# A change to a kernel

A Trainium2 kernel in raw Bass. Each change is traced through the code before it is run; then its result is given, and at the end why.

## The inputs

From the reference program:

~~~python
kernel_name = 'mk_xattn_ffn_d1_seqx_r4_0668e9'
~~~

The reference program's inputs, by name, type and shape:

~~~text
x: float32 [2, 1024, 256]
ctx_768: float32 [2, 77, 192]
L0_xattn_Wq: float32 [256, 512]
L0_xattn_Wk: float32 [192, 512]
L0_xattn_Wv: float32 [192, 512]
L0_xattn_Wo: float32 [512, 256]
L0_xattn_bo: float32 [256]
L0_ffn_w_gate: float32 [1024, 256]
L0_ffn_w_up: float32 [1024, 256]
L0_ffn_w_down: float32 [256, 1024]
~~~

## The kernel

This version passes the check below. Parts that the changes do not touch are left out, as marked.

~~~python
from contextlib import ExitStack
import concourse.bass as bass
from concourse import mybir
F32 = mybir.dt.float32
F32R = mybir.dt.float32r
F16 = mybir.dt.float16
BF16 = mybir.dt.bfloat16
ALU = mybir.AluOpType
ACT = mybir.ActivationFunctionType
AX_X = mybir.AxisListType.X
P = 128
B, S, D = 2, 1024, 256
CTX, DC = 77, 192
H, DH = 8, 64
INNER = H * DH
FF = 1024
PER_BATCH = S // P
TILES = B * PER_BATCH
KD = D // P
KC = 2
PC = DC // KC
HC = INNER // P
ROWS = H * CTX
HALF = ROWS // 2
PT = 5
PAD = PT * P
KF = FF // P
HF = FF // 2
LN_EPS = 1e-5
Q_EPS = 1e-5
SCALE = DH ** -0.5
QMAX = 127.0
F16_ZERO = 1536.0
MAGIC = float(2 ** 23 + 0x6600)
ROUND = float(3 * 2 ** 22)
XG = 4
NG = TILES // XG
WCH = 6
WC = 1024
TAIL = CTX - P // 2
WARM_UP = 7
SLOTS = 4
RING = 8
def build(nc, x, x_t, ctx_t, wq_t, wk, wv, wo, bo, wg_t, wu_t, wd_t, out):
    with ExitStack() as stack:
        def sb(name, shape, dt=F32):
            return stack.enter_context(nc.sbuf_tensor(name, shape, dt))
        def sem(name):
            return stack.enter_context(nc.semaphore(name))
        x_sb = sb("x_sb", [P, TILES, D])
        ctx_sb = sb("ctx_sb", [PC, KC, B * CTX])
        wq_sb = sb("wq_sb", [P, HC, D])
# ... lines 53 to 58 left out
        ident = sb("ident", [P, P])
        ident16 = sb("ident16", [P, P], F16)
        ones = sb("ones", [P, P])
        bias_row = sb("bias_row", [1, 32])
# ... lines 63 to 67 left out
        bw_hi = sb("bw_hi", [P, B, PT, D], F32R)
# ... lines 69 to 102 left out
        x_rounded = sb("x_rounded", [P, 2, D])
        xq_t = sb("xq_t", [P, 2, KD, P], BF16)
        g_relu = sb("g_relu", [P, 2, HF])
        g_sq = sb("g_sq", [P, 2, HF])
        h_sb = sb("h_sb", [P, 2, FF])
        h_least = sb("h_least", [P, TILES])
        h_unit_down = sb("h_unit_down", [P, TILES])
        h_amax = sb("h_amax", [P, 2])
        h_step = sb("h_step", [P, 2])
        h_mul = sb("h_mul", [P, 2])
        y_unit = sb("y_unit", [P, TILES])
        h_rounded = sb("h_rounded", [P, 2, FF])
        h_q = sb("h_q", [P, 2, FF], BF16)
        bank = [stack.enter_context(nc.psum_tensor(f"bank{n}", [P, 512], F32)) for n in range(8)]
        pt_ps = (bank[4][:, 0:3 * P], bank[5][:, 0:2 * P])
        PT_CUT = (slice(0, 3), slice(3, PT))
        ht_ps = bank[5][:, :].bitcast(F16)
        xq_ps = bank[6][:, 0:P].bitcast(F16)
        down_ps = (bank[7][:, 0:D], bank[4][:, 0:D])
        hq_t = w_sb[:, 0:2, :].rearrange("p c n -> p (c n)").bitcast(BF16).rearrange(
            "p (s k q) -> p s k q", s=SLOTS, k=KF)
        x_in = [sem(f"x_in{g}") for g in range(NG)]
        xt_in = [sem(f"xt_in{g}") for g in range(NG)]
        k_in, q_in, v_in, o_in = sem("k_in"), sem("q_in"), sem("v_in"), sem("o_in")
        w_in = [sem(f"w_in{n}") for n in range(3)]
        q_summed, q_meaned, q_centred = sem("q_summed"), sem("q_meaned"), sem("q_centred")
        ident_set, consts_set = sem("ident_set"), sem("consts_set")
        k_done, k_copied = sem("k_done"), sem("k_copied")
        v_done, v_copied, v_zeroed = sem("v_done"), sem("v_copied"), sem("v_zeroed")
        a_done, a_hi_done, a_lo_done = sem("a_done"), sem("a_hi_done"), sem("a_lo_done")
        bw_done, bw_hi_done, bw_lo_done = sem("bw_done"), sem("bw_hi_done"), sem("bw_lo_done")
        stats_done, mv_done, ve_done = sem("stats_done"), sem("mv_done"), sem("ve_done")
        rstd_done = sem("rstd_done")
# ... lines 136 to 150 left out
        xr_done, xqt_done, xqt_copied = sem("xr_done"), sem("xqt_done"), sem("xqt_copied")
        gate_up_done = sem("gate_up_done")
        relu_done, square_done, h_done = sem("relu_done"), sem("square_done"), sem("h_done")
        hamax_done, hstep_done, hmul_done = sem("hamax_done"), sem("hstep_done"), sem("hmul_done")
        yunit_done = sem("yunit_done")
        hr_done, hq_done = sem("hr_done"), sem("hq_done")
        ht_in = [sem(f"ht_in{u}") for u in range(2)]
        ht_done, ht_copied = sem("ht_done"), sem("ht_copied")
        down_done, y_done, stored = sem("down_done"), sem("y_done"), sem("stored")
        block = stack.enter_context(nc.Block())
        x_view = x.rearrange("b (p i) d -> p i b d", p=P)
        out_view = out.rearrange("b (p i) d -> p i b d", p=P)
        IG = XG // B
        def a_place(g):
            c, n = divmod(g, 4)
            first = n % 2 + 4 * (n // 2)
            return c, bank[(0, 1, 2, 3, 6, 7, 0, 1)[g]], slice(first, first + 3, 2)
        AG = 4 * KD
        def v_place(c):
            return bank[4 + c // 2][:, (c % 2) * B * CTX:(c % 2 + 1) * B * CTX]
        def v_blocks(n, e):
            rows = slice(e * DH, (e + 1) * DH)
            v = bank[4 + n][rows, 0:2 * B * CTX].rearrange("p (c b j) -> p c b j", c=2, b=B)
            place = v_diag[rows, :, 2 * n:2 * n + 2, :].rearrange("p b c r -> p c b r")
            return ((place[:, :, :, e * DH:(e + 1) * DH], v[:, :, :, 0:P // 2]),
                    (place[:, :, :, P + e * TAIL:P + (e + 1) * TAIL], v[:, :, :, P // 2:CTX]))
        BW_GROUPS = [(b, kt, min(2, PT - kt), bank[((7, 4, 5), (6, 6, 6))[b][kt // 2]]) for b in range(B) for kt in range(0, PT, 2)]
        BG = len(BW_GROUPS) // B
        def after(t, n):
            return not isinstance(t, int) or t >= n
        def inside(t):
            return not isinstance(t, int) or 0 <= t < TILES
        @block.sync
        def _(sp):
            sp.dma_start(wk_sb[:, :, :], wk.rearrange("(c p) n -> p c n", p=PC)).then_inc(k_in, 16)
            def load_x(g):
                for b in range(B):
                    sp.dma_start(x_sb[:, g * XG + b:(g + 1) * XG:B, :],
                                 x_view[:, g * IG:(g + 1) * IG, b, :]).then_inc(x_in[g], 16)
            def load_xt(g):
                sp.dma_start(xt_sb[:, g * XG:(g + 1) * XG, :, :].rearrange("p t k q -> p (t k q)"),
                             x_t[:, g * XG * D:(g + 1) * XG * D]).then_inc(xt_in[g], 16)
            def load_w(n, w):
                sp.dma_start(w_sb[:, 2 * n:2 * n + 2, :].rearrange("p c n -> p (c n)").rearrange(
                    "p (k m) -> p k m", m=w.shape[1]), w.rearrange("(k p) m -> p k m", p=P)).then_inc(w_in[n], 16)
            sp.dma_start(wq_sb[:, :, :], wq_t.rearrange("(c p) n -> p c n", p=P)).then_inc(q_in, 16)
            sp.dma_start(wv_sb[:, :, :], wv.rearrange("(c p) n -> p c n", p=PC)).then_inc(v_in, 16)
            load_xt(0)
            load_w(0, wg_t)
            load_x(0)
            sp.dma_start(wo_sb[:, :, :], wo.rearrange("(c p) n -> p c n", p=P)).then_inc(o_in, 16)
            sp.dma_start(bo_sb[:, :], bo.rearrange("(a n) -> a n", a=1)).then_inc(o_in, 16)
            load_w(1, wu_t)
            load_xt(1)
            load_x(1)
            load_w(2, wd_t)
            for g in range(2, NG):
                load_xt(g)
                load_x(g)
            def transpose_h(t, n):
                sp.wait_ge(hq_done, t + 1)
                if after(t, SLOTS):
                    sp.wait_ge(down_done, t - SLOTS + 1)
                sp.dma_start_transpose(hq_t[:, n, :, :], h_q[:, n % 2, :]).then_inc(ht_in[n % 2], 16)
            def store(t):
                sp.wait_ge(y_done, t + 1)
                sp.dma_start(out_view[:, t // B, t % B, :], x_sb[:, t, :]).then_inc(stored, 16)
            for t in range(TILES + 2):
                if t < TILES - 1:
                    transpose_h(t, t % SLOTS)
                if t >= 2:
                    store(t - 2)
            sp.wait_ge(stored, 16 * TILES)
        @block.gpsimd
        def _(pool):
            pool.memset(ident[:, :], 0.0).then_inc(ident_set, 1)
            pool.memset(ident16[:, :], 0.0).then_inc(ident_set, 1)
            pool.wait_ge(ident_set, 2)
            for m in (ident, ident16):
                pool.affine_select(out=m[:, :], in_=m[:, :], compare_op=ALU.not_equal, fill=1.0, base=0,
                                   pattern=[[-1, P]], channel_multiplier=1).then_inc(ident_set, 1)
# ... lines 232 to 239 left out
            def invert_std(g):
                tiles = slice(g * XG, (g + 1) * XG)
                pool.wait_ge(ve_done, g + 1)
                pool.tensor_tensor(rstd[:, tiles], var_eps[:, tiles], minus_half[:, tiles],
                                   ALU.pow).then_inc(rstd_done, 1)
            def normalise(t, u):
                pool.wait_ge(inv_done, t + 1)
                if after(t, 2):
                    pool.wait_ge(pt_done, 2 * t - 2)
                pool.tensor_tensor(probs[:, u, 0:HC * P].rearrange("p (h j) -> p h j", h=H),
                                   expd[:, u, :].rearrange("p (h j) -> p h j", h=H)[:, :, 0:P // 2],
                                   inv_sum[:, u, :].unsqueeze(2).to_broadcast([P, H, P // 2]), ALU.mult)
                pool.tensor_tensor(probs[:, u, HC * P:PAD].rearrange("p (c r) -> p c r", r=32)[:, :, 0:2 * TAIL]
                                   .rearrange("p c (e j) -> p c e j", e=2),
                                   expd[:, u, :].rearrange("p (c e j) -> p c e j", c=HC, e=2)[:, :, :, P // 2:CTX],
                                   inv_sum[:, u, :].rearrange("p (c e) -> p c e", e=2).unsqueeze(3)
                                   .to_broadcast([P, HC, 2, TAIL]), ALU.mult).then_inc(probs_done, 1)
            def split_x(t):
                if t >= RING:
                    pool.wait_ge(scores_done, t - RING + 1)
                if t % XG == 0:
                    pool.wait_ge(xt_in[t // XG], 16)
                pool.tensor_copy(xt_hi[:, t % RING, :, :], xt_sb[:, t, :, :]).then_inc(xt_hi_done, 1)
                pool.wait_ge(xt_hi_done, t + 1)
                pool.tensor_tensor(xt_lo[:, t % RING, :, :], xt_sb[:, t, :, :], xt_hi[:, t % RING, :, :].bitcast(F32),
                                   ALU.subtract).then_inc(xt_lo_done, 1)
            def centre(t):
                one = bass.ds(t, 1)
                pool.wait_ge(agg2_done, t + 1)
                pool.tensor_tensor(xc_sb[:, one, :], x_sb[:, one, :],
                                   mv2[:, one, 0:1].to_broadcast([P, 1, D]),
                                   ALU.subtract).then_inc(xc_done, 1)
            def invert_std2(half):
                tiles = slice(half * PER_BATCH, (half + 1) * PER_BATCH)
                pool.wait_ge(ve2_done, half + 1)
                pool.tensor_tensor(rstd2[:, tiles], var_eps2[:, tiles], minus_half[:, tiles],
                                   ALU.pow).then_inc(rstd2_done, 1)
            def round_w(n):
                one = bass.ds(n, 1)
                pool.tensor_scalar(w_sb[:, one, :], w_sb[:, one, :], w_scale[:, one], ROUND, ALU.mult,
                                   ALU.add).then_inc(w_rounded, 1)
            def round_h(t, u):
                pool.wait_ge(hmul_done, t + 1)
                if after(t, 2):
                    pool.wait_ge(hq_done, t - 1)
                pool.sem_inc(pool_waited, 1)
                pool.tensor_scalar(h_rounded[:, u, :], h_sb[:, u, :], h_mul[:, u:u + 1], MAGIC, ALU.mult,
                                   ALU.add).then_inc(hr_done, 1)
            def narrow_h(t, u, pair):
                pool.wait_ge(hr_done, t + 1)
                if after(t, 2):
                    pool.wait_ge(ht_in[u], pair * 16)
                pool.tensor_scalar(h_q[:, u, :], h_rounded[:, u, :], 1.0, -MAGIC, ALU.mult,
                                   ALU.add).then_inc(hq_done, 1)
            def round_x(t, u):
                one = bass.ds(t, 1)
                pool.wait_ge(xqt_done, t - 1)
                pool.tensor_scalar(x_rounded[:, u, :].unsqueeze(1), xc_sb[:, one, :], x_mul[:, one], MAGIC, ALU.mult,
                                   ALU.add).then_inc(xr_done, 1)
            def step(t, u):
                normalise(t, u)
                for ahead in SPLIT_IN[t]:
                    split_x(ahead)
                if after(t, 2):
                    centre(t - 2)
            SPLIT_IN = ((6, 7), (), (8, 9), (10, 11), (12,), (), (), (13,), (), (), (14,), (15,), (), (), (), ())
            for t in range(4):
                split_x(t)
            invert_std(0)
            for t in range(4, 6):
                split_x(t)
            step(0, 0)
            step(1, 1)
            invert_std(1)
            for t in range(2, TILES + 2):
                if t < TILES:
                    step(t, t % 2)
                else:
                    centre(t - 2)
                if t == 4 or t == 8:
# ... lines 320 to 333 left out
                    narrow_h(0, 0, 0)
            invert_std2(1)
            round_x(4, 0)
            round_h(1, 1)
            narrow_h(1, 1, 0)
            round_x(5, 1)
            pool.wait_ge(least_done, 2)
            for t in range(2, TILES):
                round_h(t, t % 2)
                if t < TILES - 1:
                    narrow_h(t, t % 2, t // 2)
                if inside(t + 4):
                    round_x(t + 4, t % 2)
        @block.scalar
        def _(act):
            act.dma_start(ctx_sb[:, :, :], ctx_t.rearrange("(c p) n -> p c n", p=PC)).then_inc(k_in, 16)
            def split_pt(t):
                for n in range(2):
                    act.wait_ge(pt_done, 2 * t + n + 1)
                    act.activation(pt_hi[:, PT_CUT[n], :], pt_ps[n].rearrange("p (k q) -> p k q", q=P),
                                   ACT.Copy).then_inc(pt_hi_done, 1)
            def round_bw(n):
                b, kt, count, ps = BW_GROUPS[n]
                act.wait_ge(bw_done, n + 1)
                act.activation(bw_hi[:, b, kt:kt + count, :].rearrange("p k d -> p (k d)"), ps[:, 0:count * D],
                               ACT.Copy).then_inc(bw_hi_done, 1)
            def exps(t, u):
                act.wait_ge(bias_done, t + 1)
                if after(t, 2):
                    act.wait_ge(probs_done, t - 1)
                for h in range(H):
                    ps = bank[2 * u + h // (H // 2)]
                    col = (h % (H // 2)) * CTX
                    last = act.activation(expd[:, u, h * CTX:(h + 1) * CTX], ps[:, col:col + CTX], ACT.Exp,
                                          bias=exp_bias[:, u, h:h + 1], scale=rstd[:, bass.ds(t, 1)],
                                          accum_out=exp_sum[:, u, h:h + 1])
                last.then_inc(exp_done, 1)
            def sum_w(n):
                act.wait_ge(w_in[n], 16)
                if n:
                    act.wait_ge(w_abs_done, 1)
                act.activation(h_rounded[:, :, :].rearrange("p u f -> p (u f)"), w_sb[:, 2 * n:2 * n + 2, :].rearrange("p c n -> p (c n)"),
                               ACT.Abs, accum_out=w_sum[:, n:n + 1]).then_inc(w_abs_done, 1)
            def step(t, u):
                split_pt(t)
                if inside(t + 2):
                    exps(t + 2, u)
            act.wait_ge(k_done, 1)
            act.activation(kv_t[:, 0:3, :], bank[6][:, 0:3 * B * CTX].rearrange("p (c n) -> p c n", c=3),
                           ACT.Copy).then_inc(k_copied, 1)
            act.activation(kv_t[:, 3, :], bank[7][:, 0:B * CTX], ACT.Copy).then_inc(k_copied, 1)
            act.wait_ge(v_done, 1)
            act.wait_ge(v_zeroed, 1)
            for e in range(2):
                for place, ps in v_blocks(0, e):
                    act.activation(place, ps, ACT.Copy).then_inc(v_copied, 1)
            for g in range(AG):
                c, ps, heads = a_place(g)
                act.wait_ge(a_done, g + 1)
                act.activation(a_hi[:, :, c, :].rearrange("p b (h j) -> p h b j", h=H)[:, heads],
                               ps[:, 0:2 * B * CTX].rearrange("p (h b j) -> p h b j", h=2, b=B),
                               ACT.Copy).then_inc(a_hi_done, 1)
            sum_w(0)
            exps(0, 0)
            exps(1, 1)
            step(0, 0)
            round_bw(BG)
            step(1, 1)
            round_bw(BG + 1)
            round_bw(BG + 2)
            sum_w(2)
            step(2, 0)
            step(3, 1)
            with act.Fori(2, 6) as pair:
                step(2 * pair, 0)
                step(2 * pair + 1, 1)
            def gate_relu(t, f):
                act.wait_ge(gate_up_done, 2 * t + f + 1)
                if after(t, 1):
                    act.wait_ge(square_done, 2 * t + f - 1)
                act.activation(g_relu[:, f, :], bank[2 * f][:, :], ACT.Relu).then_inc(relu_done, 1)
            def gate_square(t, f):
                act.wait_ge(relu_done, 2 * t + f + 1)
                if after(t, 1):
                    act.wait_ge(h_done, 2 * t + f - 1)
                act.activation(g_sq[:, f, :], g_relu[:, f, :], ACT.Square).then_inc(square_done, 1)
            def copy_last_ht():
                act.wait_ge(ht_done, 1)
                act.wait_ge(down_done, TILES - SLOTS)
                act.activation(hq_t[:, SLOTS - 1, :, :].rearrange("p k q -> p (k q)"), ht_ps, ACT.Copy,
                               bias=-F16_ZERO).then_inc(ht_copied, 1)
            def copy_xqt(t, u):
                act.wait_ge(xqt_done, t + 1)
                if after(t, 2):
                    act.wait_ge(gate_up_done, 2 * t - 2)
                act.activation(xq_t[:, u, :, :].rearrange("p k q -> p (k q)"), xq_ps, ACT.Copy,
                               bias=-F16_ZERO).then_inc(xqt_copied, 1)
            def ff_step(t, u):
                if inside(t + 2):
                    gate_relu(t + 2, 0)
                if inside(t + 2):
                    gate_square(t + 2, 0)
                if inside(t + 3):
                    copy_xqt(t + 3, 1 - u)
                if inside(t + 2):
                    gate_relu(t + 2, 1)
                if inside(t + 2):
                    gate_square(t + 2, 1)
            step(TILES - 4, 0)
            copy_xqt(0, 0)
            step(TILES - 3, 1)
            split_pt(TILES - 2)
            gate_relu(0, 0)
            gate_square(0, 0)
            copy_xqt(1, 1)
            gate_relu(0, 1)
            gate_square(0, 1)
            split_pt(TILES - 1)
            for t in range(-1, 2):
                ff_step(t, t % 2)
            with act.Fori(1, PER_BATCH - 2) as pair:
                ff_step(2 * pair, 0)
                ff_step(2 * pair + 1, 1)
            for t in range(TILES - 4, TILES):
                ff_step(t, t % 2)
            copy_last_ht()
        @block.vector
        def _(dve):
            def ln_stats(g):
                for t in range(g * XG, (g + 1) * XG):
                    tile_stats(t)
                gather_stats(g)
            def tile_stats(t):
                if t % XG == 0:
                    dve.wait_ge(x_in[t // XG], 16 * B)
                dve.bn_stats(stats[:, t, :], x_sb[:, t, :]).then_inc(stats_done, 1)
            def gather_stats(g):
                for t in range(g * XG, (g + 1) * XG):
                    dve.wait_ge(stats_done, t + 1)
                    dve.bn_aggr(mv[:, t, :], stats[:, t, :]).then_inc(mv_done, 1)
                dve.wait_ge(mv_done, (g + 1) * XG)
                dve.tensor_scalar(var_eps[:, g * XG:(g + 1) * XG], mv[:, g * XG:(g + 1) * XG, 1], LN_EPS, None,
                                  ALU.add).then_inc(ve_done, 1)
            def centre_q():
                dve.wait_ge(q_in, 16)
                dve.tensor_reduce(wq_sum[:, :], wq_sb[:, :, :], AX_X, ALU.add).then_inc(q_summed, 1)
                dve.wait_ge(q_summed, 1)
                dve.tensor_scalar(wq_mean[:, :], wq_sum[:, :], 1.0 / D, None, ALU.mult).then_inc(q_meaned, 1)
                dve.wait_ge(q_meaned, 1)
                for c in range(HC):
                    dve.tensor_scalar(wq_sb[:, c, :], wq_sb[:, c, :], wq_mean[:, c:c + 1], SCALE, ALU.subtract,
                                      ALU.mult).then_inc(q_centred, 1)
            def score_max(t, u):
                dve.wait_ge(scores_done, t + 1)
                if after(t, 2):
                    dve.wait_ge(exp_done, t - 1)
                for n in range(2):
                    last = dve.tensor_reduce(neg_max[:, u, n * H // 2:(n + 1) * H // 2],
                                             bank[2 * u + n][:, 0:HALF].rearrange("p (h j) -> p h j", j=CTX),
                                             AX_X, ALU.max, negate=True)
                last.then_inc(max_done, 1)
            def scale_max(t, u):
                dve.wait_ge(max_done, t + 1)
                if isinstance(t, int) and t % XG == 0:
                    dve.wait_ge(rstd_done, t // XG + 1)
                dve.tensor_scalar(exp_bias[:, u, :], neg_max[:, u, :], rstd[:, bass.ds(t, 1)], None,
                                  ALU.mult).then_inc(bias_done, 1)
            def invert(t, u):
                dve.wait_ge(exp_done, t + 1)
                dve.reciprocal(inv_sum[:, u, :], exp_sum[:, u, :]).then_inc(inv_done, 1)
            def split_pt(t):
                for n in range(2):
                    dve.wait_ge(pt_hi_done, 2 * t + n + 1)
                    dve.tensor_tensor(pt_lo[:, PT_CUT[n], :], pt_ps[n].rearrange("p (k q) -> p k q", q=P),
                                      pt_hi[:, PT_CUT[n], :].bitcast(F32), ALU.subtract).then_inc(pt_lo_done, 1)
            def split_bw(n):
                b, kt, count, ps = BW_GROUPS[n]
                hi, lo = (m[:, b, kt:kt + count, :].rearrange("p k d -> p (k d)") for m in (bw_hi, bw_lo))
                if n < BG:
                    dve.wait_ge(bw_done, n + 1)
                    dve.tensor_copy(hi, ps[:, 0:count * D]).then_inc(bw_hi_done, 1)
                dve.wait_ge(bw_hi_done, n + 1)
                dve.tensor_tensor(lo, ps[:, 0:count * D], hi.bitcast(F32), ALU.subtract).then_inc(bw_lo_done, 1)
            def residual(t, u):
                one = bass.ds(t, 1)
                dve.wait_ge(attn_done, t + 1)
                dve.tensor_tensor(x_sb[:, one, :], x_sb[:, one, :], bank[7][:, 0:D].unsqueeze(1),
                                  ALU.add).then_inc(x1_done, 1)
            def residual_stats(t, u):
                dve.wait_ge(x1_done, t + 1)
                dve.bn_stats(stats2[:, u, :].unsqueeze(1), x_sb[:, bass.ds(t, 1), :]).then_inc(stats2_done, 1)
            def aggregate(t, u):
                dve.wait_ge(stats2_done, t + 1)
                dve.bn_aggr(mv2[:, bass.ds(t, 1), :].rearrange("p a b -> p (a b)"), stats2[:, u, :]
                            ).then_inc(agg2_done, 1)
            def add_eps(half):
                tiles = slice(half * PER_BATCH, (half + 1) * PER_BATCH)
                dve.wait_ge(agg2_done, (half + 1) * PER_BATCH)
                dve.tensor_scalar(var_eps2[:, tiles], mv2[:, tiles, 1], LN_EPS, None, ALU.add).then_inc(ve2_done, 1)
            def magnitude(t):
                one = bass.ds(t, 1)
                dve.wait_ge(xc_done, t + 1)
                dve.tensor_reduce(x_amax[:, one], xc_sb[:, one, :], AX_X, ALU.max,
                                  apply_absolute_value=True).then_inc(xamax_done, 1)
            def clip_w(n):
                one = bass.ds(n, 1)
                dve.wait_ge(w_rounded, n + 1)
                dve.tensor_scalar(w_q[:, one, :], w_sb[:, one, :], ROUND, 1.0, ALU.subtract,
                                  ALU.min).then_inc(w_clipped, 1)
            def clip_w_below(n):
                one = bass.ds(n, 1)
                dve.wait_ge(w_clipped, n + 1)
                dve.tensor_scalar(w_q[:, one, :], w_q[:, one, :], -1.0, None, ALU.max).then_inc(w_quantised, 1)
            def step(t, u):
                if inside(t + 1):
                    invert(t + 1, 1 - u)
                if after(t, 1):
                    residual(t - 1, 1 - u)
                if t == 1:
                    split_bw(BG + 1)
                split_pt(t)
                if t < 2:
                    split_bw(BG + 2 * t)
                if after(t, 1):
                    residual_stats(t - 1, 1 - u)
                if after(t, 2):
                    magnitude(t - 2)
                if after(t, 1):
                    aggregate(t - 1, 1 - u)
                if inside(t + 3):
                    score_max(t + 3, 1 - u)
                    scale_max(t + 3, 1 - u)
            def quantiser_x(half):
                tiles = slice(half * PER_BATCH, (half + 1) * PER_BATCH)
                base = 8 * half
                dve.wait_ge(xamax_done, (half + 1) * PER_BATCH)
                dve.wait_ge(rstd2_done, half + 1)
                dve.tensor_tensor(x_step[:, tiles], x_amax[:, tiles], rstd2[:, tiles], ALU.mult).then_inc(xcoef, 1)
                dve.wait_ge(xcoef, base + 1)
                dve.tensor_scalar(x_step[:, tiles], x_step[:, tiles], Q_EPS, None, ALU.max).then_inc(xcoef, 1)
                dve.wait_ge(xcoef, base + 2)
                dve.reciprocal(x_inv[:, tiles], x_step[:, tiles]).then_inc(xcoef, 1)
                dve.tensor_tensor(x_step2[:, tiles], x_step[:, tiles], x_step[:, tiles], ALU.mult).then_inc(xcoef, 1)
                dve.wait_ge(xcoef, base + 4)
                dve.scalar_tensor_tensor(x_mul[:, tiles], x_inv[:, tiles], QMAX, rstd2[:, tiles], ALU.mult,
                                         ALU.mult).then_inc(xcoef, 1)
                dve.scalar_tensor_tensor(h_unit[:, tiles], x_step2[:, tiles], w_gain[:, 0:1], x_step[:, tiles],
                                         ALU.mult, ALU.mult).then_inc(xcoef, 1)
                dve.wait_ge(xcoef, base + 6)
                dve.reciprocal(x_inv[:, tiles], h_unit[:, tiles]).then_inc(xcoef, 1)
                dve.tensor_scalar(h_unit_down[:, tiles], h_unit[:, tiles], w_mean[:, 2:3], None,
                                  ALU.mult).then_inc(xcoef, 1)
                dve.wait_ge(xcoef, base + 8)
                dve.tensor_scalar(h_least[:, tiles], x_inv[:, tiles], Q_EPS, None, ALU.mult).then_inc(least_done, 1)
                dve.wait_ge(least_done, half + 1)
# ... lines 589 to 591 left out
            for e in range(2):
                for place, ps in v_blocks(1, e):
                    dve.tensor_copy(place, ps).then_inc(v_copied, 1)
            for g in range(AG):
                c, ps, heads = a_place(g)
                hi, lo = (m[:, :, c, :].rearrange("p b (h j) -> p h b j", h=H)[:, heads] for m in (a_hi, a_lo))
                dve.wait_ge(a_hi_done, g + 1)
                dve.tensor_tensor(lo, ps[:, 0:2 * B * CTX].rearrange("p (h b j) -> p h b j", h=2, b=B),
                                  hi.bitcast(F32), ALU.subtract).then_inc(a_lo_done, 1)
            ln_stats(0)
            score_max(0, 0)
# ... lines 603 to 621 left out
            dve.wait_ge(w_sum_done, 1)
            dve.tensor_scalar(w_mean[:, 0:3], bank[6][:, 0:3], 1.0 / (FF * D), Q_EPS, ALU.mult,
                              ALU.max).then_inc(w_consts, 1)
            dve.wait_ge(w_consts, 1)
# ... lines 626 to 631 left out
            def round_x(t, u):
                one = bass.ds(t, 1)
                if after(t, 2):
                    dve.wait_ge(xqt_done, t - 1)
                dve.tensor_scalar(x_rounded[:, u, :].unsqueeze(1), xc_sb[:, one, :], x_mul[:, one], MAGIC, ALU.mult,
                                  ALU.add).then_inc(xr_done, 1)
            def gated(t, u, f):
                dve.wait_ge(square_done, 2 * t + f + 1)
                if f == 0 and after(t, 2):
                    dve.wait_ge(hr_done, t - 1)
                dve.tensor_tensor(h_sb[:, u, f * HF:(f + 1) * HF], bank[2 * f + 1][:, :], g_sq[:, f, :],
                                  ALU.mult).then_inc(h_done, 1)
            def magnitude_h(t, u):
                dve.wait_ge(h_done, 2 * t + 2)
                dve.tensor_reduce(h_amax[:, u:u + 1], h_sb[:, u, :], AX_X, ALU.max,
                                  apply_absolute_value=True).then_inc(hamax_done, 1)
            def step_h(t, u):
                dve.wait_ge(hamax_done, t + 1)
                dve.tensor_scalar(h_step[:, u:u + 1], h_amax[:, u:u + 1], h_least[:, bass.ds(t, 1)], 1.0 / QMAX,
                                  ALU.max, ALU.mult).then_inc(hstep_done, 1)
            def invert_step_h(t, u):
                dve.wait_ge(hstep_done, t + 1)
                if after(t, 2):
                    dve.wait_ge(hr_done, t - 1)
                dve.reciprocal(h_mul[:, u:u + 1], h_step[:, u:u + 1]).then_inc(hmul_done, 1)
            def unit_y(t, u):
                dve.tensor_scalar(y_unit[:, bass.ds(t, 1)], h_step[:, u:u + 1], h_unit_down[:, bass.ds(t, 1)], None,
                                  ALU.mult).then_inc(yunit_done, 1)
            def finish(t, u):
                one = bass.ds(t, 1)
                dve.wait_ge(yunit_done, t + 1)
                dve.wait_ge(down_done, t + 1)
                dve.scalar_tensor_tensor(x_sb[:, one, :], down_ps[u].unsqueeze(1), y_unit[:, one],
                                         x_sb[:, one, :], ALU.mult, ALU.add).then_inc(y_done, 1)
            def ff_step(t, u):
                if inside(t + 1) and after(t, -1):
                    gated(t + 1, 1 - u, 1)
                if inside(t + 1) and after(t, -1):
                    magnitude_h(t + 1, 1 - u)
                if after(t, 3):
                    finish(t - 3, 1 - u)
                if inside(t + 1) and after(t, -1):
                    step_h(t + 1, 1 - u)
                if inside(t + 2):
                    gated(t + 2, u, 0)
                if inside(t + 1) and after(t, -1):
                    invert_step_h(t + 1, 1 - u)
                if inside(t + 1) and after(t, -1):
                    unit_y(t + 1, 1 - u)
            for t in range(5, 12):
                step(t, t % 2)
                if t < 8:
                    tile_stats(2 * XG + t)
                if t == 7:
                    gather_stats(3)
# ... lines 687 to 696 left out
            for t in range(12, TILES):
# ... lines 698 to 701 left out
                if t == 14:
                    ff_step(-2, 0)
            ff_step(-1, 1)
            last_u = (TILES - 1) % 2
            residual(TILES - 1, last_u)
            residual_stats(TILES - 1, last_u)
            magnitude(TILES - 2)
            aggregate(TILES - 1, last_u)
            add_eps(1)
            ff_step(0, 0)
            magnitude(TILES - 1)
            quantiser_x(1)
            ff_step(1, 1)
            ff_step(2, 0)
            with dve.Fori(1, PER_BATCH - 2) as pair:
                ff_step(2 * pair + 1, 1)
                ff_step(2 * pair + 2, 0)
            for t in range(TILES - 3, TILES):
                ff_step(t, t % 2)
            for t in range(TILES - 3, TILES):
                finish(t, t % 2)
        @block.tensor
        def _(pe):
            W2 = B * CTX
            def project(w, places, done):
                for c in range(HC):
                    for k in range(KC):
                        last = pe.matmul(places[c], w[:, k, c * P:(c + 1) * P], ctx_sb[:, k, :],
                                         start=(k == 0), stop=(k == KC - 1))
                last.then_inc(done, 1)
            def project_values(groups):
                for n in groups:
                    b, first, count, ps = BW_GROUPS[n]
                    if n > BG:
                        pe.wait_ge(bw_lo_done, n)
                    for kt in range(first, first + count):
                        o = ps[:, (kt - first) * D:(kt - first + 1) * D]
                        if kt < HC:
                            last = pe.matmul(o, v_diag[:, b, kt, 0:P], wo_sb[:, kt, :], start=True, stop=True)
                        else:
                            for c in range(HC):
                                last = pe.matmul(o[32 * c:32 * c + 32, :], v_diag[:, b, c, P:P + 32], wo_sb[:, c, :],
                                                 start=True, stop=(c > 0))
                            last = pe.matmul(o[0:32, :], bias_row[:, :], bo_sb[:, :], start=False, stop=True)
                    last.then_inc(bw_done, 1)
            def scores(t, u):
                pe.wait_ge(xt_lo_done, t + 1)
# ... lines 749 to 751 left out
                for left, rights in ((xt_hi, (a_hi, a_lo)), (xt_lo, (a_hi,))):
                    for k in range(KD):
                        for right in rights:
# ... lines 755 to 758 left out
                            n += 1
                last.then_inc(scores_done, 1)
            def transpose_p(t, u):
                pe.wait_ge(probs_done, t + 1)
                if after(t, 1):
                    pe.wait_ge(pt_lo_done, 2 * t)
                for n in range(2):
                    for k in range(PT_CUT[n].start, PT_CUT[n].stop):
                        q = (k - PT_CUT[n].start) * P
                        last = pe.transpose(pt_ps[n][:, q:q + P], probs[:, u, k * P:(k + 1) * P], ident[:, :])
                    last.then_inc(pt_done, 1)
            def attend(t, u):
                pe.wait_ge(pt_hi_done, 2 * t + 2)
                if after(t, 1):
                    pe.wait_ge(x1_done, t)
                if isinstance(t, int) and t < 2:
                    pe.wait_ge(bw_lo_done, BG * (t + 1))
                n = 0
                for left, rights in ((pt_hi, (bw_hi, bw_lo)), (pt_lo, (bw_hi,))):
                    if left is pt_lo:
                        pe.wait_ge(pt_lo_done, 2 * t + 2)
                    for k in range(PT):
                        for right in rights:
                            last = pe.matmul(bank[7][:, 0:D], left[:, k, :], right[:, u, k, :],
                                             start=(n == 0), stop=(n == 3 * PT - 1))
                            n += 1
                last.then_inc(attn_done, 1)
            def step(t, u):
                transpose_p(t, u)
                if inside(t + 3):
                    scores(t + 3, 1 - u)
                if isinstance(t, int) and t == 1:
                    project_values([BG + 2])
                if isinstance(t, int) and t == 0:
                    project_values([BG])
                attend(t, u)
                if isinstance(t, int) and t == 0:
                    project_values([BG + 1])
# ... lines 797 to 805 left out
            for pair in range(0, AG, 2):
                if pair == 6:
                    pe.wait_ge(a_lo_done, 2)
                for n in range(2):
                    for g in (pair, pair + 1):
# ... lines 811 to 815 left out
                        if n:
                            last.then_inc(a_done, 1)
            pe.wait_ge(a_lo_done, AG)
            scores(0, 0)
# ... lines 820 to 824 left out
            scores(2, 0)
            pe.wait_ge(bw_lo_done, BG)
            step(0, 0)
            step(1, 1)
# ... lines 829 to 832 left out
            pe.wait_ge(w_abs1_done, 1)
            pe.matmul(bank[6][:, 0:3], ones[:, :], w_sum[:, 0:3], start=True, stop=True).then_inc(w_sum_done, 1)
            step(5, 1)
            for t in range(6, 12):
                step(t, t % 2)
            def transpose_xq(t, u):
                pe.wait_ge(xr_done, t + 1)
                if after(t, 1):
                    pe.wait_ge(xqt_copied, t)
                for k in range(KD):
                    half_words = x_rounded[:, u, k * P:(k + 1) * P].bitcast(F16)[:, 0:2 * P:2]
                    last = pe.transpose(xq_ps[:, k * P:(k + 1) * P], half_words, ident16[:, :])
                last.then_inc(xqt_done, 1)
            def gate_up(t, u, f):
                if f == 0:
                    pe.wait_ge(xqt_copied, t + 1)
                if after(t, 1):
                    pe.wait_ge(h_done, 2 * t + f - 1)
                for m in range(2):
                    for k in range(KD):
                        last = pe.matmul(bank[2 * f + m][:, :], xq_t[:, u, k, :],
                                         w_q[:, 2 * m + k, f * HF:(f + 1) * HF],
                                         start=(k == 0), stop=(k == KD - 1))
                last.then_inc(gate_up_done, 1)
            def transpose_last_h():
                pe.wait_ge(hr_done, TILES)
                for k in range(KF):
                    half_words = h_rounded[:, 1, k * P:(k + 1) * P].bitcast(F16)[:, 0:2 * P:2]
                    last = pe.transpose(ht_ps[:, k * P:(k + 1) * P], half_words, ident16[:, :])
                last.then_inc(ht_done, 1)
            def down(t, n, pair):
                if isinstance(t, int) and t == TILES - 1:
                    pe.wait_ge(ht_copied, 1)
                else:
                    pe.wait_ge(ht_in[n % 2], (pair + 1) * 16)
                if after(t, 2):
                    pe.wait_ge(y_done, t - 1)
                for k in range(KF):
                    rhs = w_q[:, 4 + k // 4, (k % 4) * D:(k % 4 + 1) * D]
                    last = pe.matmul(down_ps[n % 2], hq_t[:, n, k, :], rhs, start=(k == 0), stop=(k == KF - 1))
                last.then_inc(down_done, 1)
            def ff_step(t, n, pair):
                u = n % 2
                if inside(t + 2):
                    gate_up(t + 2, u, 0)
                if inside(t + 3):
                    transpose_xq(t + 3, 1 - u)
                if inside(t + 2):
                    gate_up(t + 2, u, 1)
                if after(t, 2):
                    down(t - 2, (n - 2) % SLOTS, pair - 1)
            transpose_p(TILES - 4, 0)
            scores(TILES - 1, 1)
# ... lines 886 to 897 left out
            transpose_p(TILES - 1, 1)
            gate_up(1, 1, 0)
            transpose_xq(2, 0)
            attend(TILES - 1, 1)
            gate_up(1, 1, 1)
            pe.wait_ge(pt_lo_done, 2 * TILES)
            ff_step(0, 0, 0)
            pe.wait_ge(x1_done, TILES)
            pe.wait_ge(w_quantised, WCH)
            for t in range(1, 4):
                ff_step(t, t, t // 2)
            with pe.Fori(1, TILES // SLOTS - 1) as quad:
                for n in range(SLOTS):
                    ff_step(quad * SLOTS + n, n, quad * 2 + n // 2)
            for t in range(TILES - 4, TILES):
                ff_step(t, t % SLOTS, t // 2)
            transpose_last_h()
            for t in range(TILES - 2, TILES):
                down(t, t % SLOTS, t // 2)
def kernel(x, ctx_768, L0_xattn_Wq, L0_xattn_Wk, L0_xattn_Wv, L0_xattn_Wo, L0_xattn_bo,
           L0_ffn_w_gate, L0_ffn_w_up, L0_ffn_w_down):
    import numpy as np
    import concourse.bacc as bacc
    from concourse.bass_utils import run_bass_kernel_spmd
    ctx = np.asarray(ctx_768)
    arrays = {
        "x": np.asarray(x),
        "x_t": np.asarray(x).reshape(B, P, PER_BATCH, KD, P).transpose(4, 2, 0, 3, 1).reshape(P, TILES * D),
        "ctx_t": ctx.transpose(2, 0, 1).reshape(DC, B * CTX),
        "wq_t": np.asarray(L0_xattn_Wq).T,
        "wk": np.asarray(L0_xattn_Wk),
        "wv": np.asarray(L0_xattn_Wv),
        "wo": np.asarray(L0_xattn_Wo),
        "bo": np.asarray(L0_xattn_bo),
        "wg_t": np.asarray(L0_ffn_w_gate).T,
        "wu_t": np.asarray(L0_ffn_w_up).T,
        "wd_t": np.asarray(L0_ffn_w_down).T,
    }
    arrays = {k: np.ascontiguousarray(a) for k, a in arrays.items()}
    nc = bacc.Bacc("TRN2", target_bir_lowering=False, num_devices=1)
    ins = [nc.dram_tensor(k, a.shape, F32, kind="ExternalInput").ap() for k, a in arrays.items()]
    out = nc.dram_tensor("out", (B, S, D), F32, kind="ExternalOutput").ap()
    build(nc, *ins, out)
    return run_bass_kernel_spmd(nc, [arrays], core_ids=[0]).results[0]["out"]
~~~

## The check

Each version is built for the chip and then run in the instruction-level simulator with its race detector on. The run must end, and the outputs must be finite and agree with the reference within bounds. A version can fail by a data race, a semaphore race, a deadlock, NaN or inf, wrong values, a read of memory that it has not written, or a refusal by the build. The simulator fills memory that was never written with NaN and refuses most reads of bytes that still belong to an earlier tile.

## Change 1, to the kernel above

~~~diff
--- before.py
+++ after.py
@@ -40,6 +40,7 @@
 TAIL = CTX - P // 2
 WARM_UP = 7
 SLOTS = 4
+FIRST_LATE = TILES - 2
 RING = 8
 def build(nc, x, x_t, ctx_t, wq_t, wk, wv, wo, bo, wg_t, wu_t, wd_t, out):
     with ExitStack() as stack:
@@ -116,9 +117,9 @@
         bank = [stack.enter_context(nc.psum_tensor(f"bank{n}", [P, 512], F32)) for n in range(8)]
         pt_ps = (bank[4][:, 0:3 * P], bank[5][:, 0:2 * P])
         PT_CUT = (slice(0, 3), slice(3, PT))
-        ht_ps = bank[5][:, :].bitcast(F16)
+        ht_ps = [bank[2 * u][:, :].bitcast(F16) for u in range(2)]
         xq_ps = bank[6][:, 0:P].bitcast(F16)
-        down_ps = (bank[7][:, 0:D], bank[4][:, 0:D])
+        down_ps = (bank[7][:, 0:D], bank[6][:, D:2 * D])
         hq_t = w_sb[:, 0:2, :].rearrange("p c n -> p (c n)").bitcast(BF16).rearrange(
             "p (s k q) -> p s k q", s=SLOTS, k=KF)
         x_in = [sem(f"x_in{g}") for g in range(NG)]
@@ -176,6 +177,13 @@
                     (place[:, :, :, P + e * TAIL:P + (e + 1) * TAIL], v[:, :, :, P // 2:CTX]))
         BW_GROUPS = [(b, kt, min(2, PT - kt), bank[((7, 4, 5), (6, 6, 6))[b][kt // 2]]) for b in range(B) for kt in range(0, PT, 2)]
         BG = len(BW_GROUPS) // B
+        def ff_place(t, f):
+            j = 2 * t + f
+            n = j % 2 if j < 4 else (j - 2) % 3
+            return bank[2 * n][:, :], bank[2 * n + 1][:, :]
+        def last_in_place(t, f):
+            j = 2 * t + f
+            return j - 2 if j < 4 else -1 if j == 4 else j - 3
         def after(t, n):
             return not isinstance(t, int) or t >= n
         def inside(t):
@@ -216,7 +224,7 @@
                 sp.wait_ge(y_done, t + 1)
                 sp.dma_start(out_view[:, t // B, t % B, :], x_sb[:, t, :]).then_inc(stored, 16)
             for t in range(TILES + 2):
-                if t < TILES - 1:
+                if t < FIRST_LATE:
                     transpose_h(t, t % SLOTS)
                 if t >= 2:
                     store(t - 2)
@@ -302,11 +310,11 @@
                     split_x(ahead)
                 if after(t, 2):
                     centre(t - 2)
-            SPLIT_IN = ((6, 7), (), (8, 9), (10, 11), (12,), (), (), (13,), (), (), (14,), (15,), (), (), (), ())
+            SPLIT_IN = ((7, 8), (), (9, 10), (11, 12), (13,), (), (14,), (), (), (), (), (15,), (), (), (), ())
             for t in range(4):
                 split_x(t)
             invert_std(0)
-            for t in range(4, 6):
+            for t in range(4, 7):
                 split_x(t)
             step(0, 0)
             step(1, 1)
@@ -340,7 +348,7 @@
             pool.wait_ge(least_done, 2)
             for t in range(2, TILES):
                 round_h(t, t % 2)
-                if t < TILES - 1:
+                if t < FIRST_LATE:
                     narrow_h(t, t % 2, t // 2)
                 if inside(t + 4):
                     round_x(t + 4, t % 2)
@@ -352,11 +360,6 @@
                     act.wait_ge(pt_done, 2 * t + n + 1)
                     act.activation(pt_hi[:, PT_CUT[n], :], pt_ps[n].rearrange("p (k q) -> p k q", q=P),
                                    ACT.Copy).then_inc(pt_hi_done, 1)
-            def round_bw(n):
-                b, kt, count, ps = BW_GROUPS[n]
-                act.wait_ge(bw_done, n + 1)
-                act.activation(bw_hi[:, b, kt:kt + count, :].rearrange("p k d -> p (k d)"), ps[:, 0:count * D],
-                               ACT.Copy).then_inc(bw_hi_done, 1)
             def exps(t, u):
                 act.wait_ge(bias_done, t + 1)
                 if after(t, 2):
@@ -397,10 +400,7 @@
             exps(0, 0)
             exps(1, 1)
             step(0, 0)
-            round_bw(BG)
             step(1, 1)
-            round_bw(BG + 1)
-            round_bw(BG + 2)
             sum_w(2)
             step(2, 0)
             step(3, 1)
@@ -411,16 +411,16 @@
                 act.wait_ge(gate_up_done, 2 * t + f + 1)
                 if after(t, 1):
                     act.wait_ge(square_done, 2 * t + f - 1)
-                act.activation(g_relu[:, f, :], bank[2 * f][:, :], ACT.Relu).then_inc(relu_done, 1)
+                act.activation(g_relu[:, f, :], ff_place(t, f)[0], ACT.Relu).then_inc(relu_done, 1)
             def gate_square(t, f):
                 act.wait_ge(relu_done, 2 * t + f + 1)
                 if after(t, 1):
                     act.wait_ge(h_done, 2 * t + f - 1)
                 act.activation(g_sq[:, f, :], g_relu[:, f, :], ACT.Square).then_inc(square_done, 1)
-            def copy_last_ht():
-                act.wait_ge(ht_done, 1)
-                act.wait_ge(down_done, TILES - SLOTS)
-                act.activation(hq_t[:, SLOTS - 1, :, :].rearrange("p k q -> p (k q)"), ht_ps, ACT.Copy,
+            def copy_ht(t):
+                act.wait_ge(ht_done, t - FIRST_LATE + 1)
+                act.wait_ge(down_done, t - SLOTS + 1)
+                act.activation(hq_t[:, t % SLOTS, :, :].rearrange("p k q -> p (k q)"), ht_ps[t % 2], ACT.Copy,
                                bias=-F16_ZERO).then_inc(ht_copied, 1)
             def copy_xqt(t, u):
                 act.wait_ge(xqt_done, t + 1)
@@ -449,14 +449,10 @@
             gate_relu(0, 1)
             gate_square(0, 1)
             split_pt(TILES - 1)
-            for t in range(-1, 2):
+            for t in range(-1, TILES):
                 ff_step(t, t % 2)
-            with act.Fori(1, PER_BATCH - 2) as pair:
-                ff_step(2 * pair, 0)
-                ff_step(2 * pair + 1, 1)
-            for t in range(TILES - 4, TILES):
-                ff_step(t, t % 2)
-            copy_last_ht()
+            for t in range(FIRST_LATE, TILES):
+                copy_ht(t)
         @block.vector
         def _(dve):
             def ln_stats(g):
@@ -509,9 +505,8 @@
             def split_bw(n):
                 b, kt, count, ps = BW_GROUPS[n]
                 hi, lo = (m[:, b, kt:kt + count, :].rearrange("p k d -> p (k d)") for m in (bw_hi, bw_lo))
-                if n < BG:
-                    dve.wait_ge(bw_done, n + 1)
-                    dve.tensor_copy(hi, ps[:, 0:count * D]).then_inc(bw_hi_done, 1)
+                dve.wait_ge(bw_done, n + 1)
+                dve.tensor_copy(hi, ps[:, 0:count * D]).then_inc(bw_hi_done, 1)
                 dve.wait_ge(bw_hi_done, n + 1)
                 dve.tensor_tensor(lo, ps[:, 0:count * D], hi.bitcast(F32), ALU.subtract).then_inc(bw_lo_done, 1)
             def residual(t, u):
@@ -639,7 +634,7 @@
                 dve.wait_ge(square_done, 2 * t + f + 1)
                 if f == 0 and after(t, 2):
                     dve.wait_ge(hr_done, t - 1)
-                dve.tensor_tensor(h_sb[:, u, f * HF:(f + 1) * HF], bank[2 * f + 1][:, :], g_sq[:, f, :],
+                dve.tensor_tensor(h_sb[:, u, f * HF:(f + 1) * HF], ff_place(t, f)[1], g_sq[:, f, :],
                                   ALU.mult).then_inc(h_done, 1)
             def magnitude_h(t, u):
                 dve.wait_ge(h_done, 2 * t + 2)
@@ -712,11 +707,7 @@
             magnitude(TILES - 1)
             quantiser_x(1)
             ff_step(1, 1)
-            ff_step(2, 0)
-            with dve.Fori(1, PER_BATCH - 2) as pair:
-                ff_step(2 * pair + 1, 1)
-                ff_step(2 * pair + 2, 0)
-            for t in range(TILES - 3, TILES):
+            for t in range(2, TILES):
                 ff_step(t, t % 2)
             for t in range(TILES - 3, TILES):
                 finish(t, t % 2)
@@ -846,23 +837,23 @@
             def gate_up(t, u, f):
                 if f == 0:
                     pe.wait_ge(xqt_copied, t + 1)
-                if after(t, 1):
-                    pe.wait_ge(h_done, 2 * t + f - 1)
+                if last_in_place(t, f) >= 0:
+                    pe.wait_ge(h_done, last_in_place(t, f) + 1)
                 for m in range(2):
                     for k in range(KD):
-                        last = pe.matmul(bank[2 * f + m][:, :], xq_t[:, u, k, :],
+                        last = pe.matmul(ff_place(t, f)[m], xq_t[:, u, k, :],
                                          w_q[:, 2 * m + k, f * HF:(f + 1) * HF],
                                          start=(k == 0), stop=(k == KD - 1))
                 last.then_inc(gate_up_done, 1)
-            def transpose_last_h():
-                pe.wait_ge(hr_done, TILES)
+            def transpose_h(t):
+                pe.wait_ge(hr_done, t + 1)
                 for k in range(KF):
-                    half_words = h_rounded[:, 1, k * P:(k + 1) * P].bitcast(F16)[:, 0:2 * P:2]
-                    last = pe.transpose(ht_ps[:, k * P:(k + 1) * P], half_words, ident16[:, :])
+                    half_words = h_rounded[:, t % 2, k * P:(k + 1) * P].bitcast(F16)[:, 0:2 * P:2]
+                    last = pe.transpose(ht_ps[t % 2][:, k * P:(k + 1) * P], half_words, ident16[:, :])
                 last.then_inc(ht_done, 1)
             def down(t, n, pair):
-                if isinstance(t, int) and t == TILES - 1:
-                    pe.wait_ge(ht_copied, 1)
+                if t >= FIRST_LATE:
+                    pe.wait_ge(ht_copied, t - FIRST_LATE + 1)
                 else:
                     pe.wait_ge(ht_in[n % 2], (pair + 1) * 16)
                 if after(t, 2):
@@ -904,16 +895,13 @@
             ff_step(0, 0, 0)
             pe.wait_ge(x1_done, TILES)
             pe.wait_ge(w_quantised, WCH)
-            for t in range(1, 4):
-                ff_step(t, t, t // 2)
-            with pe.Fori(1, TILES // SLOTS - 1) as quad:
-                for n in range(SLOTS):
-                    ff_step(quad * SLOTS + n, n, quad * 2 + n // 2)
-            for t in range(TILES - 4, TILES):
+            for t in range(1, FIRST_LATE + 1):
                 ff_step(t, t % SLOTS, t // 2)
-            transpose_last_h()
-            for t in range(TILES - 2, TILES):
-                down(t, t % SLOTS, t // 2)
+            transpose_h(TILES - 2)
+            ff_step(TILES - 1, (TILES - 1) % SLOTS, (TILES - 1) // 2)
+            down(TILES - 2, (TILES - 2) % SLOTS, (TILES - 2) // 2)
+            transpose_h(TILES - 1)
+            down(TILES - 1, (TILES - 1) % SLOTS, (TILES - 1) // 2)
 def kernel(x, ctx_768, L0_xattn_Wq, L0_xattn_Wk, L0_xattn_Wv, L0_xattn_Wo, L0_xattn_bo,
            L0_ffn_w_gate, L0_ffn_w_up, L0_ffn_w_down):
     import numpy as np
~~~

### Trace

1. The hunks, in order.
- `FIRST_LATE = TILES - 2` is 14.
- `ht_ps` becomes banks 0 and 2, as F16. `down_ps[1]` moves from `bank[4][:, 0:D]` to `bank[6][:, D:2 * D]`.
- `ff_place` and `last_in_place` rotate gate/up over three bank pairs.
- SP, and Pool's `narrow_h`, stop at tile 13.
- `SPLIT_IN` is shifted, and the prologue splits 0..6.
- ACT: `round_bw` is removed, relu reads through `ff_place`, `copy_ht` handles two tiles, and the loop is unrolled.
- DVE: `split_bw` always makes `hi`, `gated` uses `ff_place`, and the loop is unrolled.
- PE: new `h_done` wait, `transpose_h` for 14 and 15, `down` waits on `ht_copied`, and the loop is unrolled.

2. Does the rotation name the right previous user? With j = 2t+f, j=0..3 use pairs 0,1,0,1. Then j=4 uses pair 2 (banks 4,5), j=5 pair 0, j=6 pair 1, j=7 pair 2, and j=31 gives 29%3=2. `last_in_place` gives -2,-1,0,1 for j=0..3, -1 for j=4, then 2, 3, 4. Pair 0 was last used by j=2 and pair 1 by j=3, so these agree. DVE runs `gated(t+1, 1)` then `gated(t+2, 0)`, so `h_done` counts j in order. `gated` j follows square j, which follows relu j, so both banks of the pair are covered by the wait for last+1.

3. j=4 has no `h_done` wait. Who last reads banks 4 and 5? The attention's `split_pt` on ACT and then DVE. `gate_up(2, 0, 0)` is in `ff_step(0, 0, 0)`, directly after `pe.wait_ge(pt_lo_done, 2 * TILES)`, and `pt_lo` follows `pt_hi`. That wait closes it.

4. Late tiles. `transpose_h(14)` writes bank 0, last used by j=29 (27%3=0). `hr_done` at 15 follows `hmul_done` 15, which follows `h_done` 30, so j=29 has been read. `transpose_h(15)` writes bank 2, last used by j=30, and `hr_done` 16 follows `h_done` 32. Eight blocks of 128 F16 make 2048 bytes, exactly one bank.
`copy_ht(14)` waits `down_done` 11, so `down(10)` has released slot 2. `copy_ht(15)` waits 12, so `down(11)` has released slot 3.
`round_h(15)` waits `hq_done` 14, which `narrow_h(13)` supplies. Buffer 0 of `h_rounded` is not rewritten after tile 14.
`down(13)` waits `ht_in[1]` at 7*16, met by odd tiles 1..13. `down(15)` waits `y_done` 14, from `finish(13)`, which needs only `down_done` 14. The tail has no cycle.

5. Pool splits. The order is 0..6, then 7,8 | 9,10 | 11,12 | 13 | 14 | 15: each once and ascending, as `xt_hi_done, t + 1` requires. Could an earlier split deadlock? Split 12, in step 3, waits `scores_done` 5, which is `scores(4)` in PE step 1. Split 13, in step 4, waits 6, in PE step 2, whose `transpose_p(2)` needs `probs_done` 3, already given. Split 14, in step 6, waits 7, in PE step 3. `magnitude(t - 2)` needs only centres that Pool has passed. The body of `scores` is partly left out, but no printed wait closes a cycle.

6. `split_bw(3..5)` on DVE. PE step 0 projects group 3 after `scores(3)`, and DVE step 0 waits `bw_done` 4. Group 4 is projected after `attend(0)`, and DVE step 1 takes it after `residual(0)`. Group 5 waits `bw_lo_done` 5 and is taken after `split_pt(1)`. `attend(1)` waits 6. The copy of a PSUM tile to F32R in SBUF is the form already used for groups 0..2, and `bw_hi_done` now has a single incrementer. No cycle appears.

7. Unrolled loops. ACT runs -1..15, DVE continues 2..15, and PE runs 1..14 and then 15. `inside` cuts the ends. `copy_xqt(t)` waits `gate_up_done` 2t-2, which frees `xq_t[u]`.

8. Bank 6 now has two tenants. `xq_ps` is fp32 columns 0..127, and `down_ps[1]` is columns 256..511, so the bytes are disjoint. Can the written-bits be damaged? The Trainium skill's PSUM page says a 2-byte PE transpose clears the bank's bits, but not its data. The eight matmuls of `down` are issued with no transpose between them, so the sum survives.

9. Are different engines kept apart in bank 6? The same page says two engines in one bank and quadrant at once raise a collision even at disjoint columns. Take PE `ff_step(6)`: `transpose_xq(9, 1)` writes bank 6. `down(3)` went to bank 6 in `ff_step(5)`, and `finish(3)` on DVE reads it.
What PE has waited for: `gate_up(8, 0, 0)` has j=16 and waits `h_done` 14, which is `gated(6, 1)` in DVE `ff_step(5)`. `finish(3)` is in DVE `ff_step(6)`, after `gated(7, 1)`. `down(3)` waited only `y_done` 2. `xr_done` 10 comes from Pool's `round_x(9)` after tile 5's `round_h`, whose `hmul_done` 6 comes from DVE `ff_step(4)`. `xqt_copied` 9 involves ACT, and `copy_xqt(8)` waits `gate_up_done` 14, a PE count. None of these implies `y_done` 4. A PE write and a DVE read of bank 6 are unordered.

10. ACT against PE. In `ff_step(5)` PE issues `transpose_xq(8)`, `gate_up(7, 1, 1)` and `down(3)`. `copy_xqt(8)` on ACT reads bank 6 after `xqt_done` 9. `down(3)` waits `ht_in[1]` 32 and `y_done` 2, and the `gate_up` before it has j=15 and waits `h_done` 13. ACT issues `copy_xqt(8)` after square j=14, while `h_done` 13 needs only square j=12. Nothing makes `down(3)` wait for the copy, so this pair is unordered too.

11. ACT against DVE. `copy_xqt(9)` and `finish(3)` both read bank 6, after `xqt_done` 10 and `down_done` 4 respectively, with no wait between them. Before the change the odd down output was in bank 4, away from `xq_ps`.

12. Weighing. Rotation counts, late tiles, splits and `bw` work all close, and no byte overlap, deadlock or wrong value was found. What remains is bank 6, shared by PE, ACT and DVE with no ordering, recurring about every second tile in steady state. The forecast is a PSUM bank conflict, reported as a race. The doubt is whether the detector compares banks or only bytes; if only bytes, the version should pass, with step 8 closing the riskiest access.

Verdict before the run: it fails with a data race (chance of passing: 42 in 100).

### Result

The version failed with a data race.

~~~text
PsumBankConflict: PSUM bank conflict (core 0): Activation READ(bank6) and the earlier PE WRITE(bank6) both use PSUM bank 6, partitions 0-31, and nothing orders them: the earlier instruction is PE instruction #648 and engine Activation is only synchronized with PE instructions through #636.
Prior Instruction I-2490 :  PE Matmult out=[dt.float32@bank6_set+256:[[512, 128], [1, 256]]] in=[dt.bfloat16@w_q_set+5888:[[6144, 128], [1, 256]], dt.bfloat16@w_sb_set+1920:[[12288, 128], [1, 128]]] start_tensor_calc=False stop_tensor_calc=True tile_size=(128, 128) tile_position=(0, 0)  update:S[down_done]++1
Current Instruction I-755 : ACT Activation wait:S[gate_up_done]>=10 out=[dt.bfloat16@xq_t_set:[[512, 128], [1, 256]]] in=[dt.float16@bank6_set:[[1024, 128], [1, 256]], -1536, 1, 0] func=ActivationFunctionType.Copy  update:S[xqt_copied]++1
~~~

## Trying a fix

Step 10 found this. The earlier PE write carries `down_done` and reads `w_sb_set+1920`, slot 1: `down(1)`. The ACT read with `gate_up_done` 10 is `copy_xqt(6)`. `down_ps[1]` must leave bank 6; bank 7 serves both parities if `down(t)` waits for `finish(t - 1)`.

~~~diff
--- before.py
+++ after.py
@@ -120,5 +120,5 @@
         ht_ps = [bank[2 * u][:, :].bitcast(F16) for u in range(2)]
         xq_ps = bank[6][:, 0:P].bitcast(F16)
-        down_ps = (bank[7][:, 0:D], bank[6][:, D:2 * D])
+        down_ps = (bank[7][:, 0:D], bank[7][:, D:2 * D])
         hq_t = w_sb[:, 0:2, :].rearrange("p c n -> p (c n)").bitcast(BF16).rearrange(
             "p (s k q) -> p s k q", s=SLOTS, k=KF)
@@ -857,6 +857,6 @@
                 else:
                     pe.wait_ge(ht_in[n % 2], (pair + 1) * 16)
-                if after(t, 2):
-                    pe.wait_ge(y_done, t - 1)
+                if after(t, 1):
+                    pe.wait_ge(y_done, t)
                 for k in range(KF):
                     rhs = w_q[:, 4 + k // 4, (k % 4) * D:(k % 4 + 1) * D]
~~~

Bank 6 is left to `xq_ps` in this phase. In bank 7 every `down(t)` now follows the DVE read of `finish(t - 1)`. The risk is a cycle: `down(t)` in PE step t+2 waits for DVE step t+2, whose preceding `gated(t + 3, 1)` needs only gate/up work issued in PE step t+1. The tail needs `y_done` 14 and 15, from finishes whose downs are already issued. A fault in another bank hidden by this one is the remaining doubt. Chance of passing: 85 in 100.

The patched version passed the check.

The run confirms that moving odd `down` outputs out of bank 6, with the added wait, passes; the patched version was not run on a chip. The fault is cured. Given up: `down(t)` no longer overlaps `finish(t - 1)`. "needs only gate/up work" omits `square_done`, which ACT supplies. Neither hunk was tested alone.

## Why change 1 failed

The deciding rule: two engines' accesses to one PSUM bank and quadrant conflict when nothing orders them, even at disjoint columns; the Trainium skill's PSUM page says that two engines there at once collide. By that page, a chip raises `PSUM_COLLISION` and may return wrong data when the two overlap in time.

In the starting kernel odd tiles used bank 4, apart from `xq_ps`. Bank 6 then had PE and ACT alone in this phase, ordered by `xqt_done` and `xqt_copied`.

The trace in hindsight. Step 10 decided it: `down(3)` against `copy_xqt(8)` is the reported pair two tiles later. Steps 9 and 11 name further unordered pairs in bank 6, PE against DVE and ACT against DVE. No run shows them, and the patched version has neither, because no `down` uses bank 6.

Step 4 is false in "needs only `down_done` 14": `finish(13)` also has `dve.wait_ge(yunit_done, t + 1)`, so `yunit_done` 14. Step 9 is false in "`down(3)` waited only `y_done` 2": it also waits `ht_in[1]` at 32, as step 10 implies by naming both waits. Step 12 is too wide in "with no ordering": `xqt_done` and `xqt_copied` order each transpose and its copy, and `down_done` orders each `down` before its `finish`. None of these changes the finding.

The doubt in step 12, banks or bytes, is settled: the checker compares banks. Step 5 leaned on partly left-out `scores`; the run of the patched version ended, so no deadlock was hidden there.

To carry over. When a change moves a PSUM output into a bank that is still in use for another purpose, check that any two accesses by different engines to the same 32-partition quadrant of that bank are ordered by a wait or a chain of waits, even where the columns are disjoint.
